# A change to a kernel

A Trainium2 kernel in raw Bass. Each change is traced through the code before it is run; then its result is given, and at the end why.

## The inputs

The reference program's inputs, by name, type and shape:

~~~text
x: float32 [32, 128, 128]
ctx_1024: float32 [32, 128, 128]
mask_BxS2_bf1: bool [32, 128]
mask_BxS_ik0: int32 [32, 128]
L0_xattn_Wq: float32 [128, 128]
L0_xattn_bq: float32 [128]
L0_xattn_Wk: float32 [128, 128]
L0_xattn_bk: float32 [128]
L0_xattn_Wv: float32 [128, 128]
L0_xattn_bv: float32 [128]
L0_xattn_Wo: float32 [128, 128]
L0_xattn_bo: float32 [128]
L0_ffn_w_gate: float32 [128, 8]
L0_ffn_w1: float32 [8, 128, 512]
L0_ffn_w2: float32 [8, 512, 128]
L1_xattn_Wq: float32 [128, 1024]
L1_xattn_Wkv: float32 [128, 2048]
L1_xattn_Wout: float32 [1024, 128]
L1_xattn_bout: float32 [128]
L1_ffn_w1: float32 [128, 512]
L1_ffn_b1: float32 [512]
L1_ffn_w2: float32 [512, 128]
L1_ffn_b2: float32 [128]
~~~

## The kernel

This version passes the check below. Parts that the changes do not touch are left out, as marked.

~~~python
import concourse.bass as bass
from concourse import mybir
from contextlib import ExitStack
FP32 = mybir.dt.float32
FP32R = mybir.dt.float32r
BF16 = mybir.dt.bfloat16
U8 = mybir.dt.uint8
U32 = mybir.dt.uint32
I32 = mybir.dt.int32
ALU = mybir.AluOpType
ACT = mybir.ActivationFunctionType
AXX = mybir.AxisListType.X
NB = 32
P = 128
NH = 16
G = 4
NU = NH // G
DH0 = P // NH
# ... lines 19 to 22 left out
HC = 4
REPS = 4
TILE = 2 * P
REGION = NB * P + TILE
MAX_TILES = 2 * NB * P // TILE + NE
EPS = 1e-5
FILL0 = 1e8
FILL1 = 1e6
def bf16_parts(value):
    import numpy as np
    parts, rest = [], np.float32(value)
    for _ in range(3):
        bits = np.array([rest], np.float32).view(np.uint32)
        part = ((bits + 0x7FFF + ((bits >> 16) & 1)) & 0xFFFF0000).astype(np.uint32).view(np.float32)[0]
        parts.append(float(part))
        rest = np.float32(rest - part)
    return parts
def over_steps(engine, step, first, last, ahead, behind=2):
    loop_start = (behind + 1) // 2
    loop_end = (NB - 1 - ahead) // 2
    for n in range(first, 2 * loop_start):
        step(n, n % 2)
    with engine.Fori(loop_start, loop_end) as i:
        step(i * 2, 0)
        step(i * 2 + 1, 1)
    for n in range(2 * loop_end, last + 1):
        step(n, n % 2)
def exists(m):
    return not isinstance(m, int) or 0 <= m < NB
# ... lines 52 to 55 left out
def wait(engine, semaphore, value):
    if isinstance(value, int) and value <= 0:
        return
    engine.wait_ge(semaphore, value)
def build(nc, x, ctx_in, mask_keys, mask_queries, wq0, bq0, wk0, bk0, wv0, bv0, wo0, bo0,
          gate_w, moe_w1, moe_w2, wq1, wkv1, wout1, bout1, ffn_w1, ffn_b1, ffn_w2, ffn_b2, out, c_dram, xs, ys):
    ctx = ExitStack()
    with ctx:
        def sb(name, shape, dt=FP32):
            return ctx.enter_context(nc.sbuf_tensor(name, shape, dt))
        def sem(name):
            return ctx.enter_context(nc.semaphore(name))
        ctx.enter_context(nc.allow_non_contiguous_dma(reason="small bias and weight layouts"))
        bank = [ctx.enter_context(nc.psum_tensor(f"bank{i}", [P, 512], FP32)) for i in range(8)]
        S_BANK, T_BANK = bank[0:2], bank[2:4]
# ... lines 71 to 73 left out
        one1 = sb("one1", [1, 1])
# ... lines 75 to 78 left out
        region = sb("region", [P, NE])
        upper = sb("upper", [P, P], BF16)
        onesb = sb("onesb", [P, P], BF16)
# ... lines 82 to 93 stand in the diff
        mk_bc = sb("mk_bc", [P, NB * P], U8)
        mk3 = sb("mk3", [3, NB * P], U8)
        mk_rows = sb("mk_rows", [P, NB * P], BF16)
# ... lines 97 to 104 left out
        A = sb("A", [P, NH, P])
# ... lines 106 to 117 left out
        XN = sb("XN", [P, 2, P])
        CX = sb("CX", [P, 2, P])
        XCT = sb("XCT", [P, 2, 2, P])
# ... lines 121 to 127 stand in the diff
        V1 = wide[:, 0:2 * PAIRS, :].rearrange("p (a k) s -> p a (k s)", a=2).rearrange("p a (h d) -> p a h d", h=NH)
        OT = wide[:, 2 * PAIRS:, :].rearrange("p (a k) s -> p a k s", a=2)
        OT0 = sb("OT0", [P, 2, P])
# ... lines 131 to 134 left out
        PR = sb("PR", [P, NU, G * P])
        PT = sb("PT", [P, 2, G * P])
        XND = sb("XND", [P, P])
        XDT = sb("XDT", [P, P])
        H = sb("H", [P, 2, HC, P])
# ... lines 140 to 161 left out
        XL, XT, YB = (PR[:, k, 0:TILE].rearrange("p (h s) -> p h s", h=2) for k in range(3))
        gidx = sb("gidx", [P, 2, 2], U32)
        GY = QF[:, 0, :, :].rearrange("p (a i) s -> p a i s", a=2)
        acc = QF[:, 1, 0:2, :]
        ld_setup, ld_w0, ld_w1, ld_ffn, ld_x = (sem(s) for s in ("ld_setup", "ld_w0", "ld_w1", "ld_ffn", "ld_x"))
        const_ready, pool_self, dve_self = (sem(s) for s in ("const_ready", "pool_self", "dve_self"))
        set_pe, set_copy, rows_moved, bd_zeroed = (sem(s) for s in ("set_pe", "set_copy", "rows_moved", "bd_zeroed"))
# ... lines 169 to 171 left out
        def wait_apart(engine, *counts):
            counts = [(s, v if isinstance(v, int) else engine.to_reg(v)) for s, v in counts]
            engine.wait_ge(const_ready, 1)
            for s, v in counts:
                wait(engine, s, v)
# ... lines 177 to 183 stand in the diff
        b = names("b", "xl tr xt h0 h1 hr0 hr1 y0 y1 yc0 yc1 st")
        mix = names("mix", "idx g0 g1 first done")
        d = names("d", "stat var veps rstd xn tr xct h hr y x")
# ... lines 187 to 189 left out
        def norm_dve_stats(dve, s, prev_x, m, p):
            if prev_x is not None:
                wait(dve, prev_x, m + 1)
            nc.vector.bn_stats(stats[:, p, :], X[:, m, :]).then_inc(s["stat"], 1)
            wait_apart(dve, (s["stat"], m + 1), (s["rstd"], m - 1))
            nc.vector.bn_aggr(mv[:, p, :], stats[:, p, :]).then_inc(s["var"], 1)
        def norm_pool(pool, s, m, p):
            p = 2 if s is d or s is rt else p
            wait_apart(pool, (s["var"], m + 1))
            nc.gpsimd.tensor_scalar(veps[:, p, :], mv[:, p, 1:2], EPS, None, ALU.add).then_inc(s["veps"], 1)
            wait(pool, s["veps"], m + 1)
            wait(pool, s["xn"], m if s is d or s is rt else m - 1)
            nc.gpsimd.tensor_tensor(rstd[:, p, :], veps[:, p, :], expo[:], ALU.pow).then_inc(s["rstd"], 1)
        def norm_dve_apply(dve, s, m, p):
            wait(dve, s["rstd"], m + 1)
            wait(dve, s["tr"], m - 1)
            nc.vector.tensor_scalar(XN[:, p, :], X[:, m, :], mv[:, p, 0:1], rstd[:, p, :],
                                    ALU.subtract, ALU.mult).then_inc(s["xn"], 1)
        def norm_alone_stats(dve, s, prev, m):
            wait_apart(dve, (prev, m + 1))
            nc.vector.bn_stats(stats[:, 2, :], X[:, bass.ds(m, 1), :].rearrange("p o d -> p (o d)")).then_inc(s["stat"], 1)
            wait_apart(dve, (s["stat"], m + 1), (s["rstd"], m))
            nc.vector.bn_aggr(mv[:, 2, :], stats[:, 2, :]).then_inc(s["var"], 1)
        def norm_alone_apply(dve, s, m):
# ... lines 214 to 217 left out
            nc.vector.tensor_scalar(XND[:], X[:, bass.ds(m, 1), :].rearrange("p o d -> p (o d)"), mv[:, 2, 0:1],
                                    rstd[:, 2, :], ALU.subtract, ALU.mult).then_inc(s["xn"], 1)
        def load_ctx(sp, s, m, p):
            wait(sp, s["tr"], m - 1)
            sp.dma_start(CX[:, p, :], ctx_in[m]).then_inc(s[f"ctx{p}"], 16)
        def scale_pool(pool, s, m, p, g):
            wait(pool, s["rd"], NU * m + g + 1)
            unit = PR[:, g, :].rearrange("p (j k) -> p j k", j=G)
            nc.gpsimd.tensor_tensor(unit, unit, rden[:, p, G * g:G * g + G].unsqueeze(2).broadcast_to([P, G, P]),
                                    ALU.mult).then_inc(s["nm"], 1)
        def diagonal(p):
            first = VZ[:, p, :, 0:DH0]
            (row, (step, count), inner) = first.ap
# ... lines 231 to 236 stand in the diff
                    for k in range(NU)]
        @block.sync
        def _(sp):
            for src, i in ((wq0, 0), (wk0, 1), (wv0, 2), (wo0, 3)):
                sp.dma_start(nat0[:, i, :], src).then_inc(ld_w0, 16)
            sp.dma_start(mq_i[:], mask_queries).then_inc(ld_setup, 16)
            sp.dma_start(mk_bc[:], flat_mask.partition_broadcast(P)).then_inc(ld_setup, 16)
# ... lines 244 to 254 stand in the diff
            sp.wait_ge(parts_ready, 1)
# ... lines 256 to 273 stand in the diff
            sp.wait_ge(rows_zeroed, 2)
            sp.dma_start(c_rows[0:3, :].rearrange("r (b s) -> r b s", b=NB), c_dram.rearrange("b r s -> r b s")).then_inc(c_loaded, 16)
            sp.wait_ge(rt["tiles"], 1)
            starts = [sp.value_load(tile_start[0:1, e:e + 1], min_val=0, max_val=MAX_TILES) for e in range(NE + 1)]
            for e in range(NE):
                fill = sp.value_load(fill_row[0:1, e:e + 1], min_val=e * REGION, max_val=e * REGION + NB * P)
                sp.dma_start(xs[bass.ds(fill, TILE), :].rearrange("(k p) d -> p k d", p=P),
                             zero[:].unsqueeze(1).broadcast_to([P, 2, P])).then_inc(rt["zeroed"], 16)
# ... lines 282 to 284 left out
            for e in range(NE):
                shift = sp.value_load(row_shift[0:1, e:e + 1], min_val=0, max_val=e * REGION)
                with sp.Fori(starts[e], starts[e + 1]) as t:
                    row = nc.s_assert_within(t * TILE + shift, e * REGION, e * REGION + NB * P)
                    wait_apart(sp, (b["tr"], t))
                    sp.dma_start(XL, xs[bass.ds(row, TILE), :].rearrange("(p h) d -> p h d", h=2)).then_inc(b["xl"], 16)
# ... lines 291 to 294 left out
            def step1(n, p):
                if exists(n + 2):
                    load_ctx(sp, c, n + 2, p)
# ... lines 298 to 300 left out
            over_steps(sp, step1, -2, NB + 1, 3)
# ... lines 302 to 304 left out
        def _(pool):
# ... lines 306 to 310 left out
            nc.gpsimd.iota(iota_e[:], [[1, NE]], base=0, channel_multiplier=0, allow_small_or_imprecise_dtypes=True)
            nc.gpsimd.iota(iota_t[:], [[TILE, NB - 1]], base=TILE, channel_multiplier=0, allow_small_or_imprecise_dtypes=True)
            nc.gpsimd.memset(onesb[:], 1.0)
            nc.gpsimd.memset(upper[:], 1.0).then_inc(pool_self, 1)
            nc.gpsimd.memset(zero[:], 0.0)
# ... lines 316 to 328 stand in the diff
            nc.gpsimd.affine_select(out=upper[:], in_=upper[:], compare_op=ALU.is_gt, fill=0.0, base=0,
                                    pattern=[[1, P]], channel_multiplier=-1).then_inc(pool_self, 1)
            nc.gpsimd.affine_select(out=ident[:], in_=ident[:], compare_op=ALU.not_equal, fill=1.0, base=0,
                                    pattern=[[-1, P]], channel_multiplier=1).then_inc(pool_self, 1)
            pool.wait_ge(pool_self, 6)
            nc.gpsimd.memset(one1[:], 1.0).then_inc(const_ready, 1)
            nc.gpsimd.memset(KBD[:].rearrange("p a g j s -> p (a g j s)").bitcast(FP32), 0.0).then_inc(bd_zeroed, 1)
            nc.gpsimd.memset(mk_rows[:], 0.0).then_inc(rows_zeroed, 1)
            nc.gpsimd.memset(c_rows[:], 0.0).then_inc(rows_zeroed, 1)
            def step0(n, p):
                if exists(n - 1):
                    wait_apart(pool, (a["rd"], n), (a["rt"], n - 1))
                    nc.gpsimd.tensor_copy(RB[:].rearrange("p (h d) -> p h d", h=NH),
# ... lines 342 to 349 stand in the diff
                        nc.gpsimd.indirect_dma_start(xs, bass.IndirectOffsetOnAxis(scat_idx[:, p, k - 1:k], 0), XK[:, p, :],
                                                     None).then_inc(rt[f"sc{p}"], 16)
# ... lines 352 to 358 stand in the diff
            with pool.Fori(0, total) as t:
                wait_apart(pool, (b["yc0"], t + 1), (b["yc1"], t + 1))
                pool.dma_start(ys[bass.ds(t * TILE, TILE), :].rearrange("(p h) d -> p h d", h=2), YB).then_inc(b["st"], 16)
            pool.wait_ge(rt["final"], 1)
            wait_apart(pool, (b["st"], total * 16))
            def step1(n, p):
                for k, (m, r, g) in enumerate(scaled_units(n, p)):
                    if exists(m):
                        scale_pool(pool, c, m, r, g)
                    if k == 0 and exists(n - 2):
                        norm_pool(pool, d, n - 2, p)
                    if k == 1 and exists(n + 2):
                        norm_pool(pool, c, n + 2, p)
                    if k == 2 and exists(n + 3):
                        g = n + 3
                        wait_apart(pool, (mix["done"], g - 1))
                        nc.gpsimd.tensor_copy(gidx[:, 1 - p, :].unsqueeze(2), slot[:, :, bass.ds(g, 1)]).then_inc(mix["idx"], 1)
                        wait_apart(pool, (mix["idx"], g + 1))
                        for i in range(2):
                            nc.gpsimd.indirect_dma_start(GY[:, 1 - p, i, :], None, ys,
                                                         bass.IndirectOffsetOnAxis(gidx[:, 1 - p, i:i + 1], 0)).then_inc(mix[f"g{1 - p}"], 16)
            over_steps(pool, step1, -3, NB + 1, 3)
        @block.scalar
        def _(act):
            for t, src in ((nat1[:, 0, :], wq1), (nat1[:, 1, :], wkv1[:, 0:INNER]), (wv1[:], wkv1[:, INNER:]),
                           (gw[:], gate_w), (wout[:], wout1.rearrange("(c p) d -> p c d", p=P))):
                act.dma_start(t, src).then_inc(ld_w1, 16)
            for t, src in ((w1[:], moe_w1.rearrange("e d h -> d e h")),
                           (w2[:], moe_w2.rearrange("e (c p) d -> p e c d", p=P)), (f1[:], ffn_w1),
                           (f2[:], ffn_w2.rearrange("(c p) d -> p c d", p=P)), (fb1[:], ffn_b1.rearrange("(c p) -> p c", p=P))):
                act.dma_start(t, src).then_inc(ld_ffn, 16)
            def read_xct(s, m, p, both, free_sem, free_count):
                M_BANK = M2_BANK if s is a else bank[7]
                act.wait_ge(s["tr"], m + 1)
                wait(act, free_sem, free_count)
                k = 2 if both else 1
                nc.scalar.activation(XCT[:, p, 0:k, :], M_BANK[:, 0:k * P].rearrange("p (k s) -> p k s", k=k),
                                     ACT.Copy).then_inc(s["xct"], 1)
            def exponentials(s, m, p, g):
                wait_apart(act, (s["mx"], NU * m + g + 1), (s["t"], NU * (m - 1) + g + 1))
                for j in range(G):
                    h = G * g + j
                    last = nc.scalar.activation(PR[:, g, j * P:(j + 1) * P], S_BANK[g % 2][:, j * P:(j + 1) * P], ACT.Exp,
                                                bias=nmx[:, p, h:h + 1], accum_out=den[:, p, h:h + 1])
                last.then_inc(s["e"], 1)
            def read_PT(s, m, g):
                act.wait_ge(s["t"], NU * m + g + 1)
# ... lines 406 to 429 stand in the diff
                    nc.scalar.activation(OT0[:, q, :], bank[6][:, 0:P], ACT.Copy).then_inc(a["oT"], 1)
                if exists(n):
# ... lines 432 to 435 left out
                if exists(m):
                    act.wait_ge(a["v0"], m + 1)
# ... lines 438 to 444 stand in the diff
            total = act.value_load(tile_start[0:1, NE:NE + 1], min_val=NE, max_val=MAX_TILES)
            with act.Fori(0, total) as t:
# ... lines 447 to 450 left out
            def step1(n, p):
                q, m = 1 - p, n + 1
                def read_v(half):
                    act.wait_ge(c["v"], 2 * m + half + 1)
                    wait(act, c["pv"], NU * (m - 1))
                    nc.scalar.activation(V1[:, q, 8 * half:8 * half + 8, :], bank[4][:].rearrange("p (h d) -> p h d", h=8),
                                         ACT.Copy).then_inc(c["vc"], 1)
                def read_heads(half):
                    act.wait_ge(c["pv"], NU * (n - 1) + 2 * half + 2)
                    wait(act, c["o"], n - 2)
                    nc.scalar.activation(OT[:, q, 4 * half:4 * half + 4, :].rearrange("p c s -> p (c s)"), bank[5 + half][:],
                                         ACT.Copy).then_inc(c["oT"], 1)
# ... lines 463 to 484 left out
            over_steps(act, step1, -2, NB + 1, 3)
        @block.vector
        def _(dve):
            chain = [0]
            def link(ins):
                chain[0] += 1
# ... lines 491 to 502 stand in the diff
            for t in range(2 * PAIRS // 4):
                dve.wait_ge(set_pe, 3 + t)
                i, k = t // 2, 4 * (t % 2)
                nc.vector.tensor_copy(qkT[:, i, k:k + 4, :].rearrange("p c s -> p (c s)"), bank[2 + t % 2][:]).then_inc(set_copy, 1)
            for g in range(NU):
                dve.wait_ge(set_pe, 7 + g)
                even_odd = A[:, 8 * (g // 2):8 * (g // 2) + 8, :].rearrange("p (j o) s -> p o j s", o=2)
                nc.vector.tensor_scalar(even_odd[:, g % 2], bank[2 + g % 2][:].rearrange("p (j s) -> p j s", j=G),
                                        float(DH1) ** -0.5, None, ALU.mult).then_inc(set_copy, 1)
# ... lines 512 to 518 stand in the diff
            nc.vector.tensor_tensor(brow_b[:, :, 2, :], brow_f[:, 0:4, 1, :], brow_b[:, :, 1, :],
                                    ALU.subtract).then_inc(parts_ready, 1)
            link(nc.vector.tensor_scalar(mq_f[:, 0, :], mq_i[:], -1.0, 1.0, ALU.mult, ALU.add))
            link(nc.vector.tensor_scalar(mq_f[:, 1, :], mq_f[:, 0, :], -FILL1, None, ALU.mult))
            link(nc.vector.tensor_copy(mq_b[:, 0, :], mq_f[:, 1, :]))
            link(nc.vector.tensor_tensor(mq_f[:, 2, :], mq_f[:, 1, :], mq_b[:, 0, :], ALU.subtract))
# ... lines 525 to 534 stand in the diff
                nc.vector.tensor_reduce(nmx[:, p, G * g:G * g + G], S_BANK[g % 2][:].rearrange("p (j k) -> p j k", j=G),
                                        AXX, ALU.max, negate=True).then_inc(s["mx"], 1)
            def sums_reciprocal(s, m, p, g):
                dve.wait_ge(s["e"], NU * m + g + 1)
                nc.vector.reciprocal(rden[:, p, G * g:G * g + G], den[:, p, G * g:G * g + G]).then_inc(s["rd"], 1)
            def read_PT(s, m, g):
                dve.wait_ge(s["t"], NU * m + g + 1)
# ... lines 542 to 548 stand in the diff
                    dve.wait_ge(a["e"], NU * n)
                    nc.vector.reciprocal(rden[:, q, :], den[:, q, :]).then_inc(a["rd"], 1)
                if exists(n - 1):
                    read_PT(a, n - 1, 2)
                if exists(n - 4):
                    dve.wait_ge(rt["cnt"], n - 3)
                    nc.vector.tensor_tensor(place[:], M_BANK[:, 0:NE], next_row[:], ALU.add).then_inc(rt["place"], 1)
                    wait(dve, rt["place"], n - 3)
                    nc.vector.tensor_tensor(next_row[:], M_BANK[:, NE:2 * NE], next_row[:], ALU.add).then_inc(rt["next"], 1)
                    nc.vector.tensor_tensor(picked[:], hot1[:], place[:].unsqueeze(1).broadcast_to([P, 2, NE]),
# ... lines 559 to 583 stand in the diff
                    dve.wait_ge(rt["lg"], n - 2)
                    nc.vector.tensor_copy(lgs[:], M_BANK[:, 0:NE]).then_inc(rt["lgc"], 1)
                if exists(n - 4):
                    wait(dve, rt["picked"], n - 3)
                    nc.vector.tensor_reduce(slot_f[:, :, bass.ds(n - 4, 1)].rearrange("p k o -> p (k o)"), picked[:], AXX,
                                            ALU.add).then_inc(rt["slots"], 1)
# ... lines 590 to 592 left out
                if exists(n - 4):
                    wait_apart(dve, (rt["slots"], n - 3), (rt[f"sc{p}"], 2 * loads(n - 6, p) if exists(n - 6) else 0))
                    nc.vector.tensor_copy(scat_idx[:, p, :].unsqueeze(2), slot_f[:, :, bass.ds(n - 4, 1)]).then_inc(rt["placed"], 1)
                if exists(n - 3):
                    wait_apart(dve, (rt["top8"], n - 2))
                    nc.vector.max_index(topi[:], top8[:], lgs[:]).then_inc(rt["topi"], 1)
                    nc.vector.tensor_copy(topv[:, :, bass.ds(n - 3, 1)], top8[:, 0:2].unsqueeze(2))
                if exists(n - 2):
                    norm_alone_apply(dve, rt, n - 2)
                if exists(n - 3):
                    wait_apart(dve, (rt["topi"], n - 2))
                    nc.vector.tensor_copy(tope[:, :, bass.ds(n - 3, 1)], topi[:, 0:2].unsqueeze(2)).then_inc(rt["tope"], 1)
                if exists(n - 3):
                    wait(dve, rt["tope"], n - 2)
                    nc.vector.tensor_tensor(hot1[:], iota_e[:].unsqueeze(1).broadcast_to([P, 2, NE]),
                                            tope[:, :, bass.ds(n - 3, 1)].broadcast_to([P, 2, NE]), ALU.is_equal).then_inc(rt["hot"], 1)
                if exists(n):
                    read_PT(a, n, 0)
                if exists(n - 3):
                    wait(dve, rt["hot"], n - 2)
                    wait(dve, rt["cnt"], n - 3)
                    nc.vector.tensor_tensor(chosen[:], hot1[:, 0, :], hot1[:, 1, :], ALU.add).then_inc(rt["chosen"], 1)
                if exists(n - 2):
# ... lines 616 to 639 stand in the diff
            e_axis = iota_e[:].unsqueeze(1).broadcast_to([P, NB, NE])
            nc.vector.tensor_copy(fill_row[:], next_row[:])
            nc.vector.tensor_tensor(gap[:], topv[:, 1, :], topv[:, 0, :], ALU.subtract).then_inc(rt["gap"], 1)
            link(nc.vector.tensor_tensor(place[:], next_row[:], region[:], ALU.subtract))
            span = route[3].rearrange("p n e -> p e n")[:, :, 0:NB - 1]
            link(nc.vector.tensor_tensor(span, place[:].unsqueeze(2).broadcast_to([P, NE, NB - 1]),
                                         iota_t[:].unsqueeze(1).broadcast_to([P, NE, NB - 1]), ALU.is_gt))
            link(nc.vector.tensor_reduce(tiles[:, 0, 0:NE], span, AXX, ALU.add))
            link(nc.vector.memset(tiles[:, 1:3, :], 0.0))
            link(nc.vector.tensor_scalar(tiles[:, 1, 1:NE + 1], tiles[:, 0, 0:NE], 1.0, None, ALU.add))
            now, other, shift = 1, 2, 1
            while shift < NE + 1:
                nc.vector.tensor_copy(tiles[:, other, 0:shift], tiles[:, now, 0:shift])
                link(nc.vector.tensor_tensor(tiles[:, other, shift:], tiles[:, now, shift:], tiles[:, now, 0:NE + 1 - shift], ALU.add))
                now, other, shift = other, now, 2 * shift
            nc.vector.tensor_copy(tile_start[:], tiles[:, now, :])
            link(nc.vector.tensor_scalar(tiles[:, 3, :], tiles[:, now, :], float(TILE), None, ALU.mult))
            link(nc.vector.tensor_tensor(place[:], region[:], tiles[:, 3, 0:NE], ALU.subtract))
# ... lines 658 to 680 left out
            def step1(n, p):
# ... lines 682 to 719 left out
                if exists(n - 2):
                    dve.wait_ge(d["tr"], n - 1)
                    wait(dve, d["h"], n - 2)
                    nc.vector.tensor_copy(XDT[:], bank[7][:, 0:P]).then_inc(d["xct"], 1)
# ... lines 724 to 727 left out
                if exists(n - 2):
                    dve.wait_ge(d["h"], n - 1)
                    wait(dve, d["y"], n - 2)
                    for k in range(HC):
                        last = nc.vector.tensor_scalar(H[:, 0, k, :], bank[4][:, k * P:(k + 1) * P], fb1[:, k:k + 1], 0.0,
                                                       ALU.add, ALU.max)
                    last.then_inc(d["hr"], 1)
# ... lines 735 to 743 left out
                if exists(n + 2):
                    norm_dve_apply(dve, c, n + 2, p)
                if exists(n - 2):
                    dve.wait_ge(d["y"], n - 1)
                    wait(dve, out_stored[p], loads(n - 4, p))
                    nc.vector.tensor_tensor(acc[:, p, :], bank[7][:, 0:P],
                                            X[:, bass.ds(n - 2, 1), :].rearrange("p o d -> p (o d)"),
                                            ALU.add).then_inc(d["x"], 1)
                if exists(n - 1):
                    dve.wait_ge(c["o"], n)
                    xrow = X[:, bass.ds(n - 1, 1), :].rearrange("p o d -> p (o d)")
                    nc.vector.tensor_tensor(xrow, bank[7][:, 0:P], xrow, ALU.add).then_inc(c["x"], 1)
            over_steps(dve, step1, -2, NB + 1, 3)
        @block.tensor
# ... lines 758 to 766 stand in the diff
            last.then_inc(set_pe, 1)
            pe.wait_ge(ld_w1, 80)
            for t in range(2 * PAIRS // 4):
# ... lines 770 to 772 left out
                for j in range(4):
                    last = nc.tensor.transpose(bank[2 + t % 2][:, j * P:(j + 1) * P], nat1[:, i, (k + j) * P:(k + j + 1) * P], ident[:])
                last.then_inc(set_pe, 1)
            for g in range(NU):
                pe.wait_ge(set_copy, 1 + 4 + max(0, g - 1))
                for j in range(G):
                    h = 8 * (g // 2) + 2 * j + g % 2
                    rows = slice(DH1 * (h % 2), DH1 * (h % 2 + 1))
                    last = mm(bank[2 + g % 2][:, j * P:(j + 1) * P], qkT[rows, 0, h // 2, :], qkT[rows, 1, h // 2, :],
                              start=True, stop=True)
                last.then_inc(set_pe, 1)
            pe.wait_ge(set_copy, 1 + 4 + NU)
            pe.wait_ge(rows_moved, 48)
            def transpose_in(s, m, p, both, m_free, m_count):
                M_BANK = M2_BANK if s is a else bank[7]
                pe.wait_ge(s["xn"], m + 1)
                if both:
                    pe.wait_ge(s[f"ctx{p}"], loads(m, p))
                wait(pe, m_free, m_count)
                last = nc.tensor.transpose(M_BANK[:, 0:P], XN[:, p, :], ident[:])
                if both:
                    last = nc.tensor.transpose(M_BANK[:, P:2 * P], CX[:, p, :], ident[:])
                last.then_inc(s["tr"], 1)
            def transpose_unit(s, m, g):
                wait(pe, s["e"] if s is a else s["nm"], NU * m + g + 1)
                wait(pe, s[f"pt{g % 2}"], 2 * m + g // 2)
                for j in range(G):
# ... lines 800 to 810 stand in the diff
                       skip_group_check=True)
                    mm(S_BANK[g % 2][:], QS[:, p, g, :], KBD[:, p, g, :, :].rearrange("p j s -> p (j s)"),
                       start=False, stop=True, skip_group_check=True).then_inc(a["s"], 1)
                def values(m, p, g):
                    wait(pe, a[f"pt{g % 2}"], 2 * m + g // 2 + 1)
                    if g == 0:
                        pe.wait_ge(a["vc"], m + 1)
                        wait(pe, a["oT"], m)
                    for j in range(G):
                        h = G * g + j
# ... lines 821 to 832 stand in the diff
                    if k == 1 and exists(n - 3):
                        wait(pe, rt["xct"], n - 2)
                        wait(pe, *((rt["next"], n - 3) if exists(n - 4) else (a["vc"], min(m, NB))))
                        mm(M_BANK[:, 0:NE], XDT[:], gw[:], start=True, stop=True).then_inc(rt["lg"], 1)
                    if exists(turned[0]):
                        transpose_unit(a, turned[0], turned[2])
                    if k == 0 and exists(n - 4):
                        wait(pe, a["vc"], min(m, NB) if isinstance(n, int) else m)
                        if isinstance(n, int) and n >= NB:
                            pe.wait_ge(rt["xct"], min(n - 2, NB))
                        wait(pe, rt["lgc"], n - 3)
# ... lines 844 to 851 stand in the diff
                        wait(pe, rt["xn"], n - 1)
                        wait(pe, *((rt["lgc"], n - 2) if exists(n - 3) else (a["vc"], m)))
                        nc.tensor.transpose(M_BANK[:, 0:P], XND[:], ident[:]).then_inc(rt["tr"], 1)
                    if k == 2 and exists(n - 1):
                        wait(pe, a["rb"], n)
                        wait(pe, a["oN"], n - 1)
                        nc.tensor.transpose(M2_BANK[:, 2 * P:3 * P], RB[:], ident[:]).then_inc(a["rt"], 1)
                    if k == 3 and exists(m):
# ... lines 860 to 878 stand in the diff
                for k in range(2):
                    last = nc.tensor.transpose(bank[2][:, k * P:(k + 1) * P], XL[:, k, :], ident[:])
                last.then_inc(b["tr"], 1)
# ... lines 882 to 884 left out
            for e in range(NE):
                with pe.Fori(starts[e], starts[e + 1]) as t:
                    pe.wait_ge(b["xt"], t + 1)
                    for k in range(2):
                        pe.wait_ge(b[f"hr{k}"], t)
                        for i in range(HC):
                            last = mm(bank[k][:, i * P:(i + 1) * P], w1[:, e, i * P:(i + 1) * P], XT[:, k, :], start=True, stop=True)
                        last.then_inc(b[f"h{k}"], 1)
                    transpose_tile(t + 1)
                    for k in range(2):
                        pe.wait_ge(b[f"hr{k}"], t + 1)
                        pe.wait_ge(b[f"yc{k}"], t)
                        for i in range(HC):
                            last = mm(bank[4 + k][:, 0:P], H[:, k, i, :], w2[:, e, i, :], start=(i == 0), stop=(i == HC - 1))
                        last.then_inc(b[f"y{k}"], 1)
            total = starts[NE]
            pe.wait_ge(c_loaded, 16)
            def step1(n, p):
                q, m = 1 - p, n + 1
                def project_v(half):
                    if half:
                        pe.wait_ge(c["vc"], 2 * m + 1)
                    else:
                        pe.wait_ge(c["yc"], NU * (m + 1))
                    mm(bank[4][:], XCT[:, q, 1, :], wv1[:, 512 * half:512 * half + 512], start=True, stop=True).then_inc(c["v"], 1)
                def project_y(g):
                    if g == 0:
                        pe.wait_ge(c["xct"], m + 1)
# ... lines 913 to 917 left out
                    for j in range(G):
                        last = mm(bank[4][:, j * P:(j + 1) * P], A[:, G * g + j, :], XCT[:, q, 0, :], start=True, stop=True)
# ... lines 920 to 928 left out
                def values(m, p, g):
# ... lines 930 to 934 left out
                    for j in range(G):
                        h = G * g + j
                        rows = slice(DH1 * (j % 2), DH1 * (j % 2 + 1))
                        cols = 2 * P * (g % 2) + P * (j // 2)
                        last = mm(bank[5 + g // 2][rows, cols:cols + P], V1[:, p, h, :], PT[:, g % 2, j * P:(j + 1) * P],
                                  start=True, stop=True)
                    last.then_inc(c["pv"], 1)
                for k, (scored, turned, used) in enumerate(slots(n, p)):
# ... lines 943 to 953 left out
                    if k == 2 and exists(n - 2):
# ... lines 955 to 960 left out
                        for kk in range(HC):
                            last = mm(bank[4][:, kk * P:(kk + 1) * P], f1[:, kk * P:(kk + 1) * P], XDT[:], start=True, stop=True)
# ... lines 963 to 1013 left out
    for name, rows in (("expert_inputs", NE * REGION), ("expert_outputs", MAX_TILES * TILE)):
        args.append(nc.dram_tensor(name, (rows, P), FP32, kind="Internal").ap())
# ... lines 1016 to 1018 left out
~~~

## The check

Each version is built for the chip and then run in the instruction-level simulator with its race detector on. The run must end, and the outputs must be finite and agree with the reference within bounds. A version can fail by a data race, a semaphore race, a deadlock, NaN or inf, wrong values, a read of memory that it has not written, or a refusal by the build. The simulator fills memory that was never written with NaN and refuses most reads of bytes that still belong to an earlier tile.

## Change 1, to the kernel above

~~~diff
--- before.py
+++ after.py
@@ -82,12 +82,12 @@
         zero = sb("zero", [P, P])
         X = sb("X", [P, NB, P])
         nat0 = sb("nat0", [P, 4, P])
-        wqk_rep = sb("wqk_rep", [P, 2, NU, P])
+        wqkT = sb("wqkT", [P, 2, P])
         wv0T = sb("wv0T", [P, P])
         wo0T = sb("wo0T", [P, P])
-        bqk = sb("bqk", [P, 2, NU])
-        patt = sb("patt", [1, 5, P])
-        pcol = sb("pcol", [P, 5])
+        bqk = sb("bqk", [P, 2])
+        patt = sb("patt", [1, P])
+        pcol = sb("pcol", [P, 1])
         brow_f = sb("brow_f", [1, 5, 3, P])
         brow_b = sb("brow_b", [1, 4, 3, P], BF16)
         brow = sb("brow", [P, 4, P], BF16)
@@ -121,7 +121,7 @@
         QF = sb("QF", [P, 2, NU, P])
         HF = sb("HF", [P, 2, NU, P])
         QS = sb("QS", [P, 2, NU, P], FP32R)
-        KS = sb("KS", [P, NU, P], FP32R)
+        QC, KC, PARTS = QF[:, 0, 0, :], QF[:, 1, 0, :], HF[:, 0, :, :]
         KBD = sb("KBD", [P, 2, NU, G, P], FP32R)
         wide = sb("wide", [P, 2 * 2 * PAIRS, P])
         XK = wide[:, 0:2, :]
@@ -177,7 +177,7 @@
         def names(prefix, words):
             return {w: sem(f"{prefix}_{w}") for w in words.split()}
         common = "stat var veps rstd xn ctx0 ctx1 tr xct "
-        a = names("a", common + "q k v0 qf kf hq hk vc qs bd ks s mx e rd rb t pt0 pt1 pv oT rt oN o x")
+        a = names("a", common + "kq v0 qc qh ql kc kh kl kw qw vc qs bd s mx e rd rb t pt0 pt1 pv oT rt oN o x")
         c = names("c", common + "v vc y yc s mx e rd nm t pt0 pt1 pv oT o x")
         rt = names("rt", "stat var veps rstd xn kept tr xct lg lgc top8 topi tope hot chosen cnt place next picked slots "
                          "placed sc0 sc1 zeroed tiles final gap egap")
@@ -231,6 +231,9 @@
             return bass.AP(first.tensor, first.offset, [row, [step + DH0, count], inner])
         def scaled_units(n, p):
             return [(n - 1, 1 - p, NU - 1)] + [(n, p, g) for g in range(NU - 1)]
+        def spread(m_parity, operand):
+            base = 2 * 4 * P * m_parity + 4 * P * operand
+            return ys[base:base + 4 * P, :]
         def slots(n, p):
             q = 1 - p
             return [((n, p, k), (n - 1, q, k + 2) if k < 2 else (n, p, k - 2), (n - 1, q, k + 1) if k < 3 else (n, p, 0))
@@ -244,11 +247,8 @@
             sp.dma_start(mk3[:], flat_mask.partition_broadcast(3)).then_inc(ld_setup, 16)
             for i, src in enumerate((bv0, bo0, bout1, ffn_b2)):
                 sp.dma_start(brow_f[0:1, i, 0, :], src.unsqueeze(0)).then_inc(ld_setup, 16)
-            for j in range(G):
-                for r in range(REPS):
-                    rows = slice((j * REPS + r) * DH0, (j * REPS + r + 1) * DH0)
-                    for i, src in enumerate((bq0, bk0)):
-                        sp.dma_start(bqk[rows, i, :], src.rearrange("(g j d) -> j d g", g=NU, j=G)[j]).then_inc(ld_setup, 16)
+            for i, src in enumerate((bq0, bk0)):
+                sp.dma_start(bqk[:, i:i + 1], src.unsqueeze(1)).then_inc(ld_setup, 16)
             for k in range(4):
                 sp.dma_start(X[:, 8 * k:8 * k + 8, :], x_v[:, 8 * k:8 * k + 8, :]).then_inc(ld_x, 16)
             sp.wait_ge(const_ready, 1)
@@ -256,18 +256,30 @@
             for r in range(3):
                 sp.dma_start(brow[r:r + 1, :, :], brow_b[0:1, :, r, :]).then_inc(rows_moved, 16)
             def step0(n, p):
-                if exists(n + 2):
-                    load_ctx(sp, a, n + 2, p)
                 if exists(n + 1):
                     m = n + 1
-                    wait_apart(sp, (a["ks"], m + 1), (a["s"], NU * (m - 1)))
+                    wait_apart(sp, (a["kw"], 16 * (m + 1)), (a["s"], NU * (m - 1)))
                     for j in range(G):
-                        rows = slice(j * REPS * DH0, (j + 1) * REPS * DH0)
-                        sp.dma_start(KBD[rows, 1 - p, :, j, :].bitcast(FP32), KS[rows, :, :].bitcast(FP32)).then_inc(a["bd"], 16)
+                        rows = spread(1 - p, 1).rearrange("(g j x) s -> j x g s", g=NU, j=G)[j]
+                        sp.dma_start(KBD[32 * j:32 * j + 32, 1 - p, :, j, :].bitcast(FP32), rows).then_inc(a["bd"], 16)
+                    wait_apart(sp, (a["qw"], 32 * (m + 1)))
+                    sp.dma_start(QS[:, 1 - p, :, :].bitcast(FP32),
+                                 spread(1 - p, 0).rearrange("(g x) s -> x g s", g=NU)).then_inc(a["qs"], 16)
+                if exists(n + 3):
+                    load_ctx(sp, a, n + 3, 1 - p)
+                if exists(n + 2):
+                    m = n + 2
+                    wait_apart(sp, (a["kl"], m + 1), (a["bd"], 16 * G * (m - 1)))
+                    sp.dma_start(spread(p, 1).rearrange("(c o i) s -> c o i s", o=2, i=2),
+                                 PARTS[:, 0:2, :].unsqueeze(1).broadcast_to([P, 2, 2, P])).then_inc(a["kw"], 16)
+                    wait_apart(sp, (a["ql"], m + 1), (a["qs"], 16 * (m - 1)))
+                    for o in range(2):
+                        sp.dma_start(spread(p, 0).rearrange("(c o i) s -> o c i s", o=2, i=2)[o],
+                                     PARTS[:, 2 + o, :].unsqueeze(1).broadcast_to([P, 2, P])).then_inc(a["qw"], 16)
             sp.wait_ge(bd_zeroed, 1)
             sp.dma_start(ys[2 * NB * P:, :].rearrange("(k p) d -> p k d", p=P),
                          zero[:].unsqueeze(1).broadcast_to([P, 2 * NE, P])).then_inc(rt["zeroed"], 16)
-            over_steps(sp, step0, -2, NB, 2)
+            over_steps(sp, step0, -3, NB, 3)
             sp.wait_ge(c_ready, 1)
             sp.dma_start(c_dram, mq_b[:]).then_inc(c_stored, 16)
             sp.wait_ge(c_stored, 16)
@@ -316,13 +328,8 @@
             nc.gpsimd.iota(next_row[:], [[REGION, NE]], base=0, channel_multiplier=0, allow_small_or_imprecise_dtypes=True)
             nc.gpsimd.iota(region[:], [[REGION, NE]], base=0, channel_multiplier=0, allow_small_or_imprecise_dtypes=True)
             for k in range(3):
-                nc.gpsimd.memset(patt[0:1, 4, k:k + 1], bf16_parts(FILL0)[k])
-            nc.gpsimd.memset(patt[0:1, 4, 3:], 0.0)
-            for k, low in ((0, (2, 3)), (1, (1, 3))):
-                row = patt[0:1, 2 * k:2 * k + 2, :].rearrange("o k (j r d) -> o k j r d", j=G, r=REPS)
-                for r in range(REPS):
-                    nc.gpsimd.memset(row[:, 0, :, r, :], -1.0 if r in low else 1.0)
-                    nc.gpsimd.memset(row[:, 1, :, r, :], 1.0 if r in low else 0.0)
+                nc.gpsimd.memset(patt[0:1, k:k + 1], bf16_parts(FILL0)[k])
+            nc.gpsimd.memset(patt[0:1, 3:], 0.0)
             pool.wait_ge(pool_self, 3)
             nc.gpsimd.memset(ones_row[0:3, :], 1.0)
             nc.gpsimd.memset(ones3[0:3, :], 1.0).then_inc(pool_self, 1)
@@ -342,8 +349,8 @@
                                           rden[:, 1 - p, :].unsqueeze(2).broadcast_to([P, NH, DH0])).then_inc(a["rb"], 1)
                 if exists(n - 2):
                     norm_pool(pool, rt, n - 2, p)
-                if exists(n + 2):
-                    norm_pool(pool, a, n + 2, p)
+                if exists(n + 3):
+                    norm_pool(pool, a, n + 3, 1 - p)
                 for k in (1, 2):
                     if exists(n - 4):
                         wait_apart(pool, (rt["placed"], n - 3), (rt["kept"], n - 3))
@@ -352,7 +359,7 @@
                 if exists(n - 2):
                     wait_apart(pool, (rt["xn"], n - 1), *([(rt[f"sc{p}"], 2 * loads(n - 4, p))] if exists(n - 4) else []))
                     nc.gpsimd.tensor_copy(XK[:, p, :], XND[:]).then_inc(rt["kept"], 1)
-            over_steps(pool, step0, -2, NB + 3, 2, 4)
+            over_steps(pool, step0, -3, NB + 3, 3, 4)
             pool.wait_ge(rt["tiles"], 1)
             total = pool.value_load(tile_start[0:1, NE:NE + 1], min_val=NE, max_val=MAX_TILES)
             pool.wait_ge(rt["zeroed"], (NE + 1) * 16)
@@ -406,24 +413,23 @@
                 wait(act, s["pv"], NU * m + g - 1)
                 nc.scalar.activation(PT[:, g % 2, :], T_BANK[g % 2][:], ACT.Copy).then_inc(s["pt1"], 1)
             def step0(n, p):
-                q, m = 1 - p, n + 1
-                if exists(m):
-                    read_xct(a, m, q, True, a["v0"], m - 1)
+                q, m, l = 1 - p, n + 1, n + 2
+                if exists(l):
+                    read_xct(a, l, p, True, a["v0"], l - 1)
                 if exists(n):
                     exponentials(a, n, p, 0)
+                if exists(l):
+                    act.wait_ge(a["kq"], l + 1)
+                    wait(act, a["ql"], l)
+                    nc.scalar.activation(QC, bank[4][:, P:2 * P], ACT.Identity, bias=bqk[:, 0:1],
+                                         scale=float(DH0) ** -0.5).then_inc(a["qc"], 1)
+                    act.wait_ge(a["qc"], l + 1)
+                    wait(act, a["qw"], 32 * l)
+                    nc.scalar.activation(PARTS[:, 2, :].bitcast(FP32R), QC, ACT.Copy).then_inc(a["qh"], 1)
+                if exists(n):
                     exponentials(a, n, p, 1)
                 if exists(n - 1):
                     read_PT(a, n - 1, 3)
-                if exists(m):
-                    act.wait_ge(a["q"], m + 1)
-                    wait(act, a["qs"], m)
-                    for g in range(NU):
-                        last = nc.scalar.activation(QF[:, 0, g, :], bank[4][:, g * P:(g + 1) * P], ACT.Identity,
-                                                    bias=bqk[:, 0, g:g + 1], scale=float(DH0) ** -0.5)
-                    last.then_inc(a["qf"], 1)
-                    act.wait_ge(a["qf"], m + 1)
-                    nc.scalar.activation(HF[:, 0, :, :].bitcast(FP32R), QF[:, 0, :, :], ACT.Copy,
-                                         scale=pcol[:, 0:1]).then_inc(a["hq"], 1)
                 if exists(n - 1):
                     act.wait_ge(a["pv"], NU * n)
                     wait(act, a["o"], n - 2)
@@ -438,7 +444,7 @@
                     wait(act, a["pv"], NU * (m - 1))
                     nc.scalar.activation(diagonal(q), M_BANK[:, 0:P].rearrange("p (h d) -> p h d", h=NH),
                                          ACT.Copy).then_inc(a["vc"], 1)
-            over_steps(act, step0, -2, NB, 2)
+            over_steps(act, step0, -3, NB, 3)
             act.wait_ge(rt["gap"], 1)
             nc.scalar.activation(egap[:], gap[:], ACT.Exp).then_inc(rt["egap"], 1)
             act.wait_ge(rt["tiles"], 1)
@@ -491,12 +497,7 @@
                 ins.then_inc(dve_self, 1)
                 dve.wait_ge(dve_self, chain[0])
             dve.wait_ge(set_pe, 2)
-            for i in range(2):
-                src = bank[1][:, i * P:(i + 1) * P].rearrange("p (g j d) -> p g j d", g=NU, j=G)
-                dst = wqk_rep[:, i, :, :].rearrange("p g (j r d) -> p g j r d", j=G, r=REPS)
-                for r in range(REPS):
-                    for g in range(NU):
-                        nc.vector.tensor_copy(dst[:, g, :, r, :], src[:, g, :, :])
+            nc.vector.tensor_copy(wqkT[:].rearrange("p i c -> p (i c)"), bank[1][:, 0:2 * P])
             nc.vector.tensor_copy(wv0T[:], bank[1][:, 2 * P:3 * P])
             nc.vector.tensor_copy(wo0T[:], bank[1][:, 3 * P:4 * P])
             nc.vector.memset(den[:, 0, :], 0.0).then_inc(set_copy, 1)
@@ -512,7 +513,7 @@
             SETUP_COPIES = 1 + 4 + NU
             dve.wait_ge(set_copy, SETUP_COPIES)
             link(nc.vector.memset(VZ[:], 0.0))
-            dve.wait_ge(ld_setup, 16 * (5 + 2 * G * REPS + 2))
+            dve.wait_ge(ld_setup, 16 * (5 + 2 + 2))
             link(nc.vector.tensor_copy(brow_b[:, :, 0, :], brow_f[:, 0:4, 0, :]))
             link(nc.vector.tensor_tensor(brow_f[:, 0:4, 1, :], brow_f[:, 0:4, 0, :], brow_b[:, :, 0, :], ALU.subtract))
             link(nc.vector.tensor_copy(brow_b[:, :, 1, :], brow_f[:, 0:4, 1, :]))
@@ -525,10 +526,10 @@
             link(nc.vector.tensor_copy(mq_b[:, 1, :], mq_f[:, 2, :]))
             nc.vector.tensor_tensor(mq_b[:, 2, :], mq_f[:, 2, :], mq_b[:, 1, :], ALU.subtract).then_inc(c_ready, 1)
             dve.wait_ge(set_pe, 1)
-            link(nc.vector.tensor_copy(pcol[:], bank[0][:, 0:5]))
+            link(nc.vector.tensor_copy(pcol[:], bank[0][:, 0:1]))
             dve.wait_ge(rows_zeroed, 1)
-            nc.vector.tensor_scalar(mk_rows[0:3, :], mk3[:], -1.0, pcol[0:3, 4:5], ALU.add, ALU.mult)
-            link(nc.vector.tensor_scalar(bqk[:, 0, :], bqk[:, 0, :], float(DH0) ** -0.5, None, ALU.mult))
+            nc.vector.tensor_scalar(mk_rows[0:3, :], mk3[:], -1.0, pcol[0:3, 0:1], ALU.add, ALU.mult)
+            link(nc.vector.tensor_scalar(bqk[:, 0:1], bqk[:, 0:1], float(DH0) ** -0.5, None, ALU.mult))
             dve.wait_ge(ld_x, 64)
             def row_max(s, m, p, g):
                 dve.wait_ge(s["s"], NU * m + g + 1)
@@ -542,7 +543,7 @@
                 wait(dve, s["pv"], NU * m + g - 1)
                 nc.vector.tensor_copy(PT[:, g % 2, :], T_BANK[g % 2][:]).then_inc(s["pt0"], 1)
             def step0(n, p):
-                q, m = 1 - p, n + 1
+                q, l = 1 - p, n + 2
                 if exists(n):
                     row_max(a, n, p, 0)
                 if exists(n - 1):
@@ -559,25 +560,23 @@
                                             ALU.mult).then_inc(rt["picked"], 1)
                 if exists(n - 2):
                     norm_alone_stats(dve, rt, a["x"], n - 2)
-                if exists(n + 2):
-                    norm_dve_stats(dve, a, None, n + 2, p)
-                if exists(m):
-                    dve.wait_ge(a["k"], m + 1)
-                    for g in range(NU):
-                        last = nc.vector.scalar_tensor_tensor(QF[:, 1, g, :], bank[4][:, g * P:(g + 1) * P],
-                                                              bqk[:, 1, g:g + 1], mk_bc[:, bass.ds(m * P, P)],
-                                                              ALU.add, ALU.mult)
-                    last.then_inc(a["kf"], 1)
+                if exists(n + 3):
+                    norm_dve_stats(dve, a, None, n + 3, q)
+                if exists(l):
+                    dve.wait_ge(a["kq"], l + 1)
+                    nc.vector.scalar_tensor_tensor(KC, bank[4][:, 0:P], bqk[:, 1:2], mk_bc[:, bass.ds(l * P, P)],
+                                                   ALU.add, ALU.mult).then_inc(a["kc"], 1)
                 if exists(n):
                     row_max(a, n, p, 1)
-                if exists(m):
-                    dve.wait_ge(a["kf"], m + 1)
-                    nc.vector.tensor_scalar(HF[:, 1, :, :].bitcast(FP32R), QF[:, 1, :, :], pcol[:, 2:3], None,
-                                            ALU.mult).then_inc(a["hk"], 1)
-                    dve.wait_ge(a["hk"], m + 1)
-                    wait(dve, a["bd"], 16 * G * m)
-                    nc.vector.scalar_tensor_tensor(KS[:], QF[:, 1, :, :], pcol[:, 3:4], HF[:, 1, :, :],
-                                                   ALU.mult, ALU.add).then_inc(a["ks"], 1)
+                if exists(l):
+                    dve.wait_ge(a["kc"], l + 1)
+                    wait(dve, a["kw"], 16 * l)
+                    nc.vector.tensor_copy(PARTS[:, 0, :].bitcast(FP32R), KC).then_inc(a["kh"], 1)
+                    dve.wait_ge(a["kh"], l + 1)
+                    nc.vector.tensor_tensor(PARTS[:, 1, :].bitcast(FP32R), KC, PARTS[:, 0, :], ALU.subtract).then_inc(a["kl"], 1)
+                    dve.wait_ge(a["qh"], l + 1)
+                    wait(dve, a["qw"], 32 * l)
+                    nc.vector.tensor_tensor(PARTS[:, 3, :].bitcast(FP32R), QC, PARTS[:, 2, :], ALU.subtract).then_inc(a["ql"], 1)
                 if exists(n):
                     row_max(a, n, p, 2)
                 if exists(n - 3):
@@ -616,24 +615,19 @@
                     dve.wait_ge(rt["tr"], n - 1)
                     wait(dve, rt["lg"], n - 2)
                     nc.vector.tensor_copy(XDT[:], M_BANK[:, 0:P]).then_inc(rt["xct"], 1)
-                if exists(m):
-                    dve.wait_ge(a["hq"], m + 1)
-                    wait(dve, a["s"], NU * (m - 1))
-                    nc.vector.scalar_tensor_tensor(QS[:, q, :, :], QF[:, 0, :, :], pcol[:, 1:2], HF[:, 0, :, :],
-                                                   ALU.mult, ALU.add).then_inc(a["qs"], 1)
                 if exists(n):
                     row_max(a, n, p, 3)
                 if exists(n - 1):
                     dve.wait_ge(a["oT"], n)
                     wait(dve, a["rt"], n)
                     nc.vector.tensor_tensor(OT0[:, q, :], OT0[:, q, :], M2_BANK[:, 2 * P:3 * P], ALU.mult).then_inc(a["oN"], 1)
-                if exists(n + 2):
-                    norm_dve_apply(dve, a, n + 2, p)
+                if exists(n + 3):
+                    norm_dve_apply(dve, a, n + 3, q)
                 if exists(n - 1):
                     dve.wait_ge(a["o"], n)
                     xrow = X[:, bass.ds(n - 1, 1), :].rearrange("p o d -> p (o d)")
                     nc.vector.tensor_tensor(xrow, M2_BANK[:, 0:P], xrow, ALU.add).then_inc(a["x"], 1)
-            over_steps(dve, step0, -2, NB + 3, 2, 4)
+            over_steps(dve, step0, -3, NB + 3, 3, 4)
             dve.wait_ge(rt["slots"], NB)
             dve.wait_ge(rt["next"], NB)
             dve.wait_ge(a["x"], NB)
@@ -758,9 +752,7 @@
         def _(pe):
             mm = nc.tensor.matmul
             pe.wait_ge(const_ready, 1)
-            for k in range(5):
-                last = mm(bank[0][:, k:k + 1], patt[0:1, k, :], one1[:], start=True, stop=True)
-            last.then_inc(set_pe, 1)
+            mm(bank[0][:, 0:1], patt[:], one1[:], start=True, stop=True).then_inc(set_pe, 1)
             pe.wait_ge(ld_w0, 64)
             for i in range(4):
                 last = nc.tensor.transpose(bank[1][:, i * P:(i + 1) * P], nat0[:, i, :], ident[:])
@@ -800,11 +792,11 @@
                     last = nc.tensor.transpose(T_BANK[g % 2][:, j * P:(j + 1) * P], PR[:, g, j * P:(j + 1) * P], ident[:])
                 last.then_inc(s["t"], 1)
             def step0(n, p):
-                q, m = 1 - p, n + 1
+                q, m, l = 1 - p, n + 1, n + 2
                 def scores(m, p, g):
                     waits = [(a["e"], NU * m + g - 1)]
                     if g == 0:
-                        waits += [(a["qs"], m + 1), (a["bd"], 16 * G * (m + 1))]
+                        waits += [(a["qs"], 16 * (m + 1)), (a["bd"], 16 * G * (m + 1))]
                     wait_apart(pe, *waits)
                     mm(S_BANK[g % 2][:].rearrange("p (j k) -> p j k", j=G), ones3[:],
                        mk_rows[:, bass.ds(m * P, P)].unsqueeze(1).broadcast_to([P, G, P]), start=True, stop=False,
@@ -821,12 +813,12 @@
                         last = mm(bank[6][:, 0:P], VZ[:, p, h, :], PT[:, g % 2, j * P:(j + 1) * P],
                                   start=(h == 0), stop=(h == NH - 1))
                     last.then_inc(a["pv"], 1)
-                def project(i, name, free_sem, free_count):
-                    pe.wait_ge(a["xct"], m + 1)
-                    wait(pe, free_sem, free_count)
-                    for g in range(NU):
-                        last = mm(bank[4][:, g * P:(g + 1) * P], wqk_rep[:, i, g, :], XCT[:, q, i, :], start=True, stop=True)
-                    last.then_inc(a[name], 1)
+                def project():
+                    pe.wait_ge(a["xct"], l + 1)
+                    wait(pe, a["kc"], l)
+                    wait(pe, a["qc"], l)
+                    mm(bank[4][:, 0:P], wqkT[:, 1, :], XCT[:, p, 1, :], start=True, stop=True)
+                    mm(bank[4][:, P:2 * P], wqkT[:, 0, :], XCT[:, p, 0, :], start=True, stop=True).then_inc(a["kq"], 1)
                 for k, (scored, turned, used) in enumerate(slots(n, p)):
                     if exists(scored[0]):
                         scores(*scored)
@@ -844,8 +836,8 @@
                         wait(pe, rt["chosen"], n - 3)
                         mm(M_BANK[:, 0:NE], upper[:], chosen[:], start=True, stop=True)
                         mm(M_BANK[:, NE:2 * NE], onesb[:], chosen[:], start=True, stop=True).then_inc(rt["cnt"], 1)
-                    if k == 0 and exists(m):
-                        transpose_in(a, m, q, True, *((a["xct"], m) if isinstance(n, int) and n < 2 else (a["x"], n - 1)))
+                    if k == 0 and exists(l):
+                        transpose_in(a, l, p, True, *((a["xct"], l) if isinstance(n, int) and n < 2 else (a["x"], n - 1)))
                     if exists(used[0]):
                         values(*used)
                     if k == 2 and exists(n - 2):
@@ -860,19 +852,17 @@
                         wait(pe, *((rt["xct"], n - 1) if exists(n - 2) else (a["vc"], m)))
                         mm(M_BANK[:, 0:P], XCT[:, q, 1, :], wv0T[:], start=True, stop=False)
                         mm(M_BANK[:, 0:P], ones3[:], brow[:, 0, :], start=False, stop=True).then_inc(a["v0"], 1)
-                    if k == 0 and exists(m):
-                        project(1, "k", a["qf"], m)
-                    if k == 1 and exists(m):
-                        project(0, "q", a["kf"], m + 1)
+                    if k == 0 and exists(l):
+                        project()
                     if k == 3 and exists(n - 1):
                         wait(pe, a["oN"], n)
-                        if exists(m):
-                            pe.wait_ge(a["xct"], m + 1)
+                        if exists(l):
+                            pe.wait_ge(a["xct"], l + 1)
                         else:
                             wait(pe, a["x"], n - 1)
                         mm(M2_BANK[:, 0:P], OT0[:, q, :], wo0T[:], start=True, stop=False)
                         mm(M2_BANK[:, 0:P], ones3[:], brow[:, 1, :], start=False, stop=True).then_inc(a["o"], 1)
-            over_steps(pe, step0, -2, NB + 3, 2, 4)
+            over_steps(pe, step0, -3, NB + 3, 3, 4)
             pe.wait_ge(ld_ffn, 80)
             def transpose_tile(t):
                 pe.wait_ge(b["xl"], t * 16 + 16)
~~~

### Trace

1. Hunks in order.
- Allocations: `wqk_rep` becomes `wqkT`; `bqk`, `patt`, `pcol` shrink; `KS` goes; `QC`, `KC`, `PARTS` become views of `QF` and `HF`.
- Semaphores: `kq qc qh ql kc kh kl kw qw` replace `q k qf kf hq hk ks`; `qs` is now raised by a DMA.
- `spread` gives 512-row pieces of `ys` in DRAM.
- SP: two bias loads; `step0` writes PARTS to DRAM and reads it back into `KBD` and `QS`; context loads run one step earlier.
- Pool: short `patt`; `norm_pool` for `n + 3`; bounds -3 and 3.
- ACT: calls `read_xct` for `l = n + 2`, and makes QC and its high part.
- DVE: one weight copy, `pcol[:, 0:1]`, KC, the high and low parts; the QS writer is removed.
- PE: one `patt` matmul, one `project()` into `bank[4]`, transposes for `l`.

2. Do the spread rows carry the right products? K writes row 4c+2o+i from PARTS[i]: kh, kl, kh, kl. Q writes 4c+2o+i from PARTS[2+o]: qh, qh, ql, ql. Their products sum to (qh+ql)(kh+kl). With c = 32g+8j+d, the row is 128g+32j+x, matching `"(g j x) s -> j x g s"` for KBD and `"(g x) s -> x g s"` for QS. The DMA shapes are [32,4,128] and [128,4,128]. Values close.

3. Does the DRAM scratch collide with other use of `ys`? The highest row is 1024+512+512 = 2048. SP's zero fill starts at 2·NB·P = 8192. Pool's `ys` stores come after routing, which follows every `a["x"]`, hence every score and its loads. This closes.

4. Loop bounds. For SP and ACT, `loop_start` = 1 and `loop_end` = 14: python n = -3..1, loop 2..27, tail 28..32. With `behind=4`: -3..3, 4..27, 28..35. `n + 3` reaches 30 inside the loop, and `n - 4` starts at 0. Parity: block n+3 uses 1-p and block n+2 uses p. This closes.

5. Could the new order deadlock? At step n PE issues scores(n,0), then transposes l. That needs xn(l), applied by DVE at the end of step n-1, and ctx(l), loaded by SP at step n-1. SP's load of n+3 waits tr ≥ n+2, which PE gives at step n-1. ACT's read_xct(l) waits v0 ≥ n+1, given at PE step n-1. `project()` needs kc ≥ l and qc ≥ l, both from the previous step. ACT's qh(l) waits qw ≥ 32·l, issued by SP at step n-1 after ql(l-1). DVE's ql(l) waits qh(l); ACT raises that before it reaches exponentials(n,1). No cycle appears at n = -2, 2 or 32.

6. Are the buffers held? QC is overwritten after `wait(act, a["ql"], l)`. PARTS[0:2] wait kw ≥ 16·l; PARTS[2] and PARTS[3] wait qw ≥ 32·l. DVE waits kh before subtracting PARTS[0]. CX parity is freed by tr ≥ m-1. KBD and QS for block n+1 follow s ≥ 4n, so scores of block n-1 are finished. At the tail, the RB transpose at k == 2 follows `wait(pe, rt["xn"], n - 1)`, which implies x(n-2) through `norm_alone_stats`. These close.

7. Is `bank[4]` read by two engines at once? After one `kq` increment, DVE reads `bank[4][:, 0:P]` for KC and ACT reads `bank[4][:, P:2 * P]` for QC. DVE waits only on kq; ACT waits on kq and the previous ql. Nothing orders the pair. The Trainium skill's PSUM page says ScalarE and VectorE reads of one bank and quadrant at once raise a collision, disjoint columns included. The removed `project(0, "q", a["kf"], m + 1)` kept the two reads apart. This is a real chip hazard. Whether a detector of races counts two reads is not shown, so it stays open as B.

8. Are the counts of `kw` and `qw` unambiguous? SP waits kw ≥ 16(n+2) at step n before issuing kw(n+2). DVE waits kw ≥ 16·l, and kw(l) needs kl(l), which comes later. Both halves of qw are waited for as 32. These close.

9. Is `bd` still unambiguous? PE, at scores(n,0), waits `(a["bd"], 16 * G * (m + 1))`, which is 64(n+1). SP issues bd(n+1) at step n after kw ≥ 16(n+2) and s ≥ 4n. The second covers only blocks up to n-1. kw(n+1) was issued at step n-1 after kl(n+1) and `bd` ≥ 64n, which covers bd(n-1), not bd(n). kl(n+1) is made in DVE step n-1, after row_max(n-1,1), so it does not follow scores(n,0).

Take n = 4. bd(4) goes out at step 3. At step 4 SP needs kw ≥ 96 and s ≥ 16, then issues bd(5). PE may still be waiting for bd ≥ 320 at scores(4,0), while bd(4) can raise the count from 256 to 320 and bd(5) onwards to 384. Increments of bd(5) can fill a count meant for bd(4).

Formerly ks(n+1) followed `wait(dve, a["bd"], 16 * G * m)`, so bd(n) had fully landed before bd(n+1) was issued. That wait is removed.

10. Does `qs` have the same form? qs(n+1) follows qw ≥ 32(n+2); qw(n+1) was issued after `(a["qs"], 16 * (m - 1))` with m = n+1, that is 16n, covering qs(n-1). PE's wait for 16(n+1) can therefore meet increments of qs(n) and qs(n+1). SP's own wait at step n for qs ≥ 16(n+1) also comes after it issued qs(n+1). Removing the DVE producer turned a one-per-step count into DMA counts shared by two transfers.

11. Can queue order close steps 9 and 10? kw(n+1) is issued on SP after bd(n) and qs(n), and its completion is waited for. The DMA page says completion is not FIFO per issuing engine, and names two DMAs in flight on one semaphore as the hazard, asking for one semaphore per slot. It also says an SDMA engine's semaphore write lands after that engine's earlier writes. kw spreads over 16 engines, which would cover bd(n) and qs(n) on the chip. A detector that orders only by semaphores would not see that. The code elsewhere uses `ctx0`/`ctx1`, `sc0`/`sc1` and `g0`/`g1` for overlapping transfers, the form a per-slot rule demands; `bd` and `qs` now lack it.

12. Operands. DVE's `tensor_tensor` has two SBUF inputs at partition 0. ACT Identity takes a [P,1] bias. The fp32r bitcasts occur on SBUF views. `mk_rows` reads `pcol[0:3, 0:1]`, copied from the output of the single `patt` matmul; the first three columns of `patt` hold the FILL0 parts. The setup count is 16·(5+2+2), equal to 2 masks, `mk3`... and the rest: 3 mask loads + 4 biases + 2 = 9. This closes.

13. Weighing. Values, bounds and progress hold. Two faults remain: the waits on `bd` and `qs` that two transfers can meet, present from the first overlapping blocks, and the unordered pair of reads in `bank[4]`. The first matches a semaphore race directly and its old guard is visibly gone; the second depends on reads being counted. The likeliest failure is the semaphore race, with a pass possible if queue order is credited.

Verdict before the run: it fails with a semaphore race (chance of passing: 36 in 100).

### Result

The version failed with a data race.

~~~text
PsumBankConflict: PSUM bank conflict (core 0): Activation READ(bank4) and the earlier DVE READ(bank4) both use PSUM bank 4, partitions 0-31, and nothing orders them: the earlier instruction is DVE instruction #32 and engine Activation is only synchronized with DVE instructions through #29.
Prior Instruction I-2510 : DVE TensorScalarPtr wait:S[a_kq]>=1 out=[dt.float32@QF_set+512:[[1024, 128], [1, 128]]] in=[dt.float32@bank4_set:[[512, 128], [1, 128]], dt.float32@bqk_set+1:[[2, 128], [1, 1]], dt.uint8@mk_bc_set:[[4096, 128], [1, 128]]] op0=AluOpType.add reverse0=False op1=AluOpType.mult reverse1=False apply_transpose=False is_tensor_scalar_addr=False is_scalar_tensor_tensor=True is_tensor_tensor_scan=False negate_second_output=False  update:S[a_kc]++1
Current Instruction I-1547 : ACT Activation wait:S[a_kq]>=1 out=[dt.float32@QF_set:[[1024, 128], [1, 128]]] in=[dt.float32@bank4_set+128:[[512, 128], [1, 128]], dt.float32@bqk_set:[[2, 128], [1, 1]], 0.3535533905932738, 0] func=ActivationFunctionType.Identity  update:S[a_qc]++1
~~~

## Trying a fix

Step 7 found this: DVE instruction #32 (I-2510, `a_kc`) and Activation I-1547 (`a_qc`) both read `bank4` after `a_kq` reaches 1; Activation knows DVE only through #29. ACT must wait for this block's `kc`, which already implies `kq` and adds no DVE dependence on later ACT work.

~~~diff
--- before.py
+++ after.py
@@ -420,5 +420,5 @@
                     exponentials(a, n, p, 0)
                 if exists(l):
-                    act.wait_ge(a["kq"], l + 1)
+                    act.wait_ge(a["kc"], l + 1)
                     wait(act, a["ql"], l)
                     nc.scalar.activation(QC, bank[4][:, P:2 * P], ACT.Identity, bias=bqk[:, 0:1],
~~~

DVE raises `kc` when its bank read is complete, and that read follows both projections, so ACT is ordered behind PE and DVE. The wait closes no printed cycle: DVE reaches `kc` needing from the current ACT step only `read_xct`, which stands earlier. The doubt is what the early stop hid: the `bd` and `qs` counts of steps 9 and 10 still rest on the order of DMA increments within each ring. Chance of passing: 57 in 100.

The patched version passed the check.

The pass confirms that waiting for `kc` orders the QC read behind KC; the patched version was not run on a chip. The patch cures the fault and keeps the merged projection and its `kq` increment. The QC read, and what follows it on ACT, now also waits for the work that DVE does before KC in the same step. It leaves the `bd` and `qs` waits as they were. That the new wait closes no cycle rests partly on left-out ACT lines; the run ended without a deadlock.

## Why change 1 failed

The deciding rule is the Trainium skill's PSUM page: ScalarE and VectorE reads of one bank and quadrant at the same time collide, disjoint columns included, and mostly return wrong data. Before the change, `project(0, "q", a["kf"], m + 1)` let Q into the bank only after the K read, and `project(1, "k", a["qf"], m)` held K back until ACT was done. Without an order the two reads can collide on the chip as well.

The trace in hindsight. Step 7 found the exact pair and rightly said that nothing orders it, but left the outcome open: "Whether a detector of races counts two reads is not shown, so it stays open as B." The page it cited lists reads against reads, and the result counts this bank conflict of two reads as a data race.

Step 13 wrongly ranked `bd` and `qs` first. The counts in steps 9 and 10 are right, but step 9's "Increments of bd(5) can fill a count meant for bd(4)" and the like conclusion of step 10 leave out the order through kw that step 11 found and step 13 set aside. An increment that a wait does not count is safe when it is ordered after the increments that the wait counts. SP waits for all 16 of kw(n+1), issued after bd(n) and qs(n). The kw transfer has 128 as its slowest dimension on both sides, so it likely uses 16 engines, and each increment is strongly ordered after that engine's earlier writes. The increments of bd(n+1) and qs(n+1) then come after those of bd(n) and qs(n) and cannot fill their counts. The patched version keeps these lines and no report came; that pass does not settle the chip.

Small slip in step 3: the scratch's highest row is 2047; 2048 is its end.

To carry over. When two projections are merged into one PSUM bank under one semaphore, check which engines access that bank afterwards: accesses by two different engines to the same bank and 32-partition quadrant, two reads included, need an order between them even at disjoint columns.
